# Start-up path reworked: rstd of the first two chunks moved from GpSimd to ScalarE and VectorE, and the PE's wait on the transposed xn split by halves

A Trainium2 kernel in raw Bass for eight cores, reviewed for correctness before it was run.

## The reference

~~~python
import numpy as np
import jax
import jax.numpy as jnp
def _softmax(x, axis=-1):
    return jax.nn.softmax(x, axis=axis)
def _gelu(x):
    return jax.nn.gelu(x, approximate=True)
def _silu(x):
    return jax.nn.silu(x)
def _sigmoid(x):
    return jax.nn.sigmoid(x)
def _layernorm(x, axis=-1, eps=1e-5):
    m = jnp.mean(x, axis=axis, keepdims=True)
    v = jnp.var(x, axis=axis, keepdims=True)
    return (x - m) / jnp.sqrt(v + eps)
def _scatter_add(tgt, idx, src, axis=0):
    return tgt.at[idx].add(src)
def _segment_sum(src, seg, n):
    return jax.ops.segment_sum(src, seg, n)
kernel_name = 'mk_recurrent_d1_jaxref_1024_83c431'
def setup_inputs(seed: int = 0):
    np.random.seed(seed)
    _w = jnp.asarray
    def _L0_attn_setup():
        import jax, jax.numpy as jnp
        import numpy as np
        D_MODEL = 1024
        NHEAD = 16
        HEAD_DIM = D_MODEL // NHEAD
        WINDOW = 128
        BATCH = 2
        SEQ = 4096
        def _sliding_window_attention(q, k, v, window):
            B, H, S, D = q.shape
            W = window
            nc = S // W
            qc = q.reshape(B, H, nc, W, D)
            kb = k.reshape(B, H, nc, W, D)
            vb = v.reshape(B, H, nc, W, D)
            kprev = jnp.pad(kb, ((0, 0), (0, 0), (1, 0), (0, 0), (0, 0)))[:, :, :-1]
            vprev = jnp.pad(vb, ((0, 0), (0, 0), (1, 0), (0, 0), (0, 0)))[:, :, :-1]
            k2 = jnp.concatenate([kprev, kb], axis=3)
            v2 = jnp.concatenate([vprev, vb], axis=3)
            scores = jnp.einsum('bhcid,bhcjd->bhcij', qc, k2) / jnp.sqrt(jnp.asarray(D, dtype=q.dtype))
            i = jnp.arange(W)[:, None]
            j = jnp.arange(2 * W)[None, :]
            band = (j >= i + 1) & (j <= i + W)
            c = jnp.arange(nc)[:, None, None]
            valid = band[None] & ((c > 0) | (j[None] >= W))
            neg_inf = jnp.asarray(-jnp.inf, dtype=scores.dtype)
            scores = jnp.where(valid[None, None], scores, neg_inf)
            attn = jax.nn.softmax(scores, axis=-1)
            out = jnp.einsum('bhcij,bhcjd->bhcid', attn, v2)
            return out.reshape(B, H, S, D)
        key = jax.random.key(seed)
        kx, kq, kk, kv, ko = jax.random.split(key, 5)
        scale = 0.02
        return {'x': jax.random.normal(kx, (BATCH, SEQ, D_MODEL), dtype=jnp.float32), 'Wq': jax.random.normal(kq, (D_MODEL, D_MODEL), dtype=jnp.float32) * scale, 'Wk': jax.random.normal(kk, (D_MODEL, D_MODEL), dtype=jnp.float32) * scale, 'Wv': jax.random.normal(kv, (D_MODEL, D_MODEL), dtype=jnp.float32) * scale, 'Wo': jax.random.normal(ko, (D_MODEL, D_MODEL), dtype=jnp.float32) * scale}
    _L0_attn_in = _L0_attn_setup()
    def _L0_ffn_setup():
        import jax, jax.numpy as jnp
        import numpy as np
        INT8_MAX = 127.0
        def _absmax_scale(x, axes):
            amax = jnp.max(jnp.abs(x), axis=axes, keepdims=True)
            return jnp.maximum(amax, 1e-12) / INT8_MAX
        key = jax.random.key(seed)
        k1, k2 = jax.random.split(key)
        lhs = jax.random.normal(k1, (4, 8192, 1024), dtype=jnp.float32)
        rhs = jax.random.normal(k2, (1024, 1024), dtype=jnp.float32)
        return {'lhs': lhs, 'rhs': rhs}
    _L0_ffn_in = _L0_ffn_setup()
    _d = {
        "L0_attn_x": _L0_attn_in["x"],
        "L0_attn_Wq": _L0_attn_in["Wq"],
        "L0_attn_Wk": _L0_attn_in["Wk"],
        "L0_attn_Wv": _L0_attn_in["Wv"],
        "L0_attn_Wo": _L0_attn_in["Wo"],
        "L0_ffn_rhs": _L0_ffn_in["rhs"],
    }
    _x0 = _d["L0_attn_x"]
    _d["L0_attn_x"] = jax.random.normal(jax.random.fold_in(jax.random.key(seed), 1), (16, 2048, 1024), dtype=_x0.dtype)
    del _x0
    return _d
def reference(L0_attn_x, L0_attn_Wq, L0_attn_Wk, L0_attn_Wv, L0_attn_Wo, L0_ffn_rhs):
    def _L0_attn_ref(x, Wq, Wk, Wv, Wo):
        import jax, jax.numpy as jnp
        import numpy as np
        D_MODEL = 1024
        NHEAD = 16
        HEAD_DIM = D_MODEL // NHEAD
        WINDOW = 128
        BATCH = 2
        SEQ = 4096
        def _sliding_window_attention(q, k, v, window):
            B, H, S, D = q.shape
            W = window
            nc = S // W
            qc = q.reshape(B, H, nc, W, D)
            kb = k.reshape(B, H, nc, W, D)
            vb = v.reshape(B, H, nc, W, D)
            kprev = jnp.pad(kb, ((0, 0), (0, 0), (1, 0), (0, 0), (0, 0)))[:, :, :-1]
            vprev = jnp.pad(vb, ((0, 0), (0, 0), (1, 0), (0, 0), (0, 0)))[:, :, :-1]
            k2 = jnp.concatenate([kprev, kb], axis=3)
            v2 = jnp.concatenate([vprev, vb], axis=3)
            scores = jnp.einsum('bhcid,bhcjd->bhcij', qc, k2) / jnp.sqrt(jnp.asarray(D, dtype=q.dtype))
            i = jnp.arange(W)[:, None]
            j = jnp.arange(2 * W)[None, :]
            band = (j >= i + 1) & (j <= i + W)
            c = jnp.arange(nc)[:, None, None]
            valid = band[None] & ((c > 0) | (j[None] >= W))
            neg_inf = jnp.asarray(-jnp.inf, dtype=scores.dtype)
            scores = jnp.where(valid[None, None], scores, neg_inf)
            attn = jax.nn.softmax(scores, axis=-1)
            out = jnp.einsum('bhcij,bhcjd->bhcid', attn, v2)
            return out.reshape(B, H, S, D)
        B, S, E = x.shape
        q = (x @ Wq.T).reshape(B, S, NHEAD, HEAD_DIM).transpose(0, 2, 1, 3)
        k = (x @ Wk.T).reshape(B, S, NHEAD, HEAD_DIM).transpose(0, 2, 1, 3)
        v = (x @ Wv.T).reshape(B, S, NHEAD, HEAD_DIM).transpose(0, 2, 1, 3)
        attn_out = _sliding_window_attention(q, k, v, WINDOW)
        attn_out = attn_out.transpose(0, 2, 1, 3).reshape(B, S, E)
        return attn_out @ Wo.T
    def _L0_ffn_ref(lhs, rhs):
        import jax, jax.numpy as jnp
        import numpy as np
        INT8_MAX = 127.0
        def _absmax_scale(x, axes):
            amax = jnp.max(jnp.abs(x), axis=axes, keepdims=True)
            return jnp.maximum(amax, 1e-12) / INT8_MAX
        lhs_scale = _absmax_scale(lhs, (2,))
        rhs_scale = _absmax_scale(rhs, (0,))
        q_lhs = jnp.clip(jnp.round(lhs / lhs_scale), -INT8_MAX, INT8_MAX).astype(jnp.int8)
        q_rhs = jnp.clip(jnp.round(rhs / rhs_scale), -INT8_MAX, INT8_MAX).astype(jnp.int8)
        acc = jax.lax.dot_general(q_lhs, q_rhs, (((2,), (0,)), ((), ())), preferred_element_type=jnp.int32)
        return acc.astype(jnp.float32) * lhs_scale * rhs_scale
    x = L0_attn_x
    xn = _layernorm(x, axis=-1)
    s = _L0_attn_ref(xn, L0_attn_Wq, L0_attn_Wk, L0_attn_Wv, L0_attn_Wo)
    g = _silu(_L0_ffn_ref(xn, L0_ffn_rhs))
    x = x + s * g
    return x
~~~

## The kernel before

This version passed the check below.

~~~python
import numpy as np
import ml_dtypes
import concourse.bass as bass
import concourse.mybir as mybir
from concourse.bass_utils import run_bass_kernel_spmd
from contextlib import ExitStack
F32 = mybir.dt.float32
BF16 = mybir.dt.bfloat16
AF = mybir.ActivationFunctionType
ALU = mybir.AluOpType
AX = mybir.AxisListType
MAGIC = 12582912.0
NC = 32
NSEQ = 16
D = 1024
VW = 16 * 65
XS, XR, QLR, VR, NSM, LAG = 4, 3, 7, 6, 8, 2
MEAN, VAR, VE, Y0, YT, RSTD, AMAX, MX, LSH, REC, SQN, BNS = 0, 1, 2, 3, 4, 5, 6, 7, 8, 9, 10, 12
SMW = 24
C_MAGIC, C_NHALF, C_RST, C_RAM, C_RSC, C_RS, SMT = 192, 194, 196, 204, 212, 224, 240
NPRE, NTL = 6, 2
PE_MASK = (0, 1, 2)
class Tokens:
    def __init__(self, named=None):
        self.count = {}
        self.named = named if named is not None else {}
        self.emit = named is not None
    def add(self, sem, n, tag):
        c = self.count.get(sem, 0) + n
        self.count[sem] = c
        if tag is not None:
            self.named[(sem, tag)] = c
def halves(k, *idx):
    return [(k, i, h) for i in idx for h in range(2)]
def slot_gaps(c):
    s = c // 2
    x = [("KQ"[c % 2 == 0], s + 1, g) for g in range(4)]
    v, f, o = halves("V", c + 2), halves("F", c - LAG), halves("O", c - LAG)
    if c < 2:
        v4, v5 = halves("V", 4), halves("V", 5)
        return ([halves("TX", 4, 5), v4, halves("TR", 0) + v5[:1], v5[1:] + halves("TR", 1)],
                [halves("TR", 2), halves("TR", 3), halves("TR", 4) + [("RS", 0, 0)], halves("TR", 5)])[c]
    if c == 2:
        return [f[:1] + x[:1] + halves("TR", 6), x[1:2] + halves("TR", 7) + [("RS", 0, 1)], f[1:] + x[2:3], x[3:]]
    if c == 3:
        return [f[:1] + x[:1], f[1:] + x[1:2], x[2:3] + halves("O", 0), x[3:] + halves("O", 1)]
    if c >= NC - 2:
        return [f[:1], f[1:], o[:1], o[1:]]
    return [f[:1] + x[:1], f[1:] + x[1:3], x[3:] + v[:1] + o[:1], v[1:] + o[1:]]
def last_groups():
    return [g for k in "FO" for g in halves(k, *range(NC - LAG, NC))]
def pe_order():
    one = lambda gs: [("G", [g], range(8)) for g in gs]
    ks = lambda k, s: [(k, s, g) for g in range(4)]
    q0, q1, k0, k1 = ks("Q", 0), ks("Q", 1), ks("K", 0), ks("K", 1)
    v0, v1 = halves("V", 0, 1), halves("V", 2, 3)
    each = lambda gs, steps: [("G", [g], steps) for g in gs]
    out = one(halves("TX", 0, 1)) + [("G", q0, range(4))] + one(halves("TX", 2, 3))
    out += [("G", q1, range(4)), ("G", q0 + q1, range(4, 6))] + each(q0 + q1, range(6, 8))
    out += [("G", k0, range(4)), ("G", k1, range(4))] + each(k0 + k1, range(4, 8)) + one(halves("TL", 0, 1))
    out += [("G", v0, range(4)), ("G", v1, range(4)), ("G", v0 + v1, range(4, 6))] + each(v0 + v1, range(6, 8))
    out.insert(-2, ("S", 0, 0))
    for c in range(NC):
        for b, gap in enumerate(slot_gaps(c)):
            if c or b:
                out.append(("S", c, b))
                out.append(("A", c, b - 1) if b else ("A", c - 1, 3))
            out += one(gap)
    return out + [("A", NC - 1, 3)] + one(last_groups())
def evacuator(g):
    k, i, h = g
    if k == "TX" and i >= 4:
        return "a"
    if k == "TR":
        return "av"[h == 0 and i >= 6]
    if k in ("TX", "TL"):
        return "av"[h == 0]
    if k in ("Q", "K"):
        return "av"[i == 1]
    return "v" if k in "FO" else "a"
def build():
    nc = bass.Bass("TRN2", target_bir_lowering=False)
    dram = lambda n, shp, dt, k="ExternalInput": nc.dram_tensor(n, shp, dt, kind=k).ap()
    x_h = dram("x", [NC * 128, D], F32)
    w_hs = [dram(n, [D, D], F32) for n in ("wqt", "wkt", "wvt", "wot")]
    rhst_h = dram("rhst", [D, D], F32)
    mask_h = dram("mask", [128, 256], BF16)
    bias_h = dram("bias", [128, 256], BF16)
    ident_h = dram("ident", [128, 128], BF16)
    y_h = dram("y", [NC * 128, D], F32, "ExternalOutput")
    order = pe_order()
    groups = list(dict.fromkeys(g for o in order if o[0] == "G" for g in o[1]))
    wide = halves("TX", 2, 3) + halves("V", 0, 1) + halves("TL", 0, 1) + [(k, 1, g) for k in "QK" for g in range(4)]
    early = [g for g in groups if g in wide]
    bank, before = {}, {}
    for r, gs in enumerate(([g for g in groups if g not in early], early)):
        for i, g in enumerate(gs):
            bank[g] = 4 * r + i % 4
            if i >= 4:
                before[g] = gs[i - 4]
    with ExitStack() as es:
        sb = lambda n, cols, dt: es.enter_context(nc.sbuf_tensor(n, [128, cols], dt))
        wq, wk, wv, wo = [sb(n, 8192, BF16) for n in ("wq", "wk", "wv", "wo")]
        qrhs = sb("qrhs", 8192, BF16)
        xs = [sb(f"xs{i}", 1024, F32) for i in range(XS)]
        xr = [sb(f"xr{i}", 1024, F32) for i in range(XR)]
        xnr = [sb(f"xnr{i}", 1024, BF16) for i in range(2)]
        qlr = [sb(f"qlr{i}", 1024, BF16) for i in range(2)]
        xnt = [sb(f"xnt{i}", 2048, BF16) for i in range(2)]
        qlt = [sb(f"qlt{i}", 1024, BF16) for i in range(QLR)]
        qt = [sb(f"qt{i}", 2048, BF16) for i in range(2)]
        kt = [sb(f"kt{i}", 2048, BF16) for i in range(2)]
        vv = [sb(f"vv{i}", VW, BF16) for i in range(VR)]
        ee = [sb(f"ee{i}", 1024, BF16) for i in range(4)]
        ao = [sb(f"ao{i}", 1024, BF16) for i in range(2)]
        aot = [sb(f"aot{i}", 1024, BF16) for i in range(2)]
        zb, tb = sb("zz", 1024, F32), sb("tt", 1024, F32)
        zz, tt = [[t[:, h * 512:(h + 1) * 512] for h in range(2)] for t in (zb, tb)]
        gg = [sb(f"gg{i}", 1024, F32) for i in range(2)]
        rsb = sb("rsb", 1024, F32)
        mask = sb("mask_s", 256, BF16)
        bias = sb("bias_s", 256, BF16)
        ones = sb("ones_s", 128, F32)
        ident = sb("ident_s", 128, BF16)
        sm = sb("sm", SMT, F32)
        ps = lambda n, cols: es.enter_context(nc.psum_tensor(n, [128, cols], F32))
        pj = [ps(f"pj{i}", 512) for i in range(4)]
        psc = ps("psc", 1024)
        pav = [ps(f"pav{i}", 512) for i in range(2)]
        banks = [p[:] for p in pj + pav] + [psc[:, 0:512], psc[:, 512:1024]]
        names = ["t", "a", "v", "p", "lm", "li", "lb", "stl"]
        names += [f"w{w}{k}" for w in "qkvo" for k in range(8)]
        names += [f"lx{i}" for i in range(XS)] + [f"lr{i}" for i in range(XR)] + [f"st{i}" for i in range(XR)]
        names += [f"{n}{i}" for n in ("txn", "tql", "tao") for i in range(2)]
        names += [f"rh{i}" for i in range(8)]
        S = {n: es.enter_context(nc.semaphore("s_" + n)) for n in names}
        nc.const_aps.register(F32, MAGIC, sm[:, C_MAGIC:C_MAGIC + 1])
        block = es.enter_context(nc.Block())
        tok = [Tokens()]
        def op(fn, sem=None, tag=None, n=1):
            if tok[0].emit:
                i = fn()
                if sem is not None:
                    i.then_inc(S[sem], n)
            if sem is not None:
                tok[0].add(sem, n, tag)
        def need(eng, sem, tag):
            if tok[0].emit:
                eng.wait_ge(S[sem], tok[0].named[(sem, tag)])
        def landed(eng, sem, nth):
            if tok[0].emit:
                eng.wait_ge(S[sem], 16 * (nth + 1))
        def own(eng, sem):
            if tok[0].emit:
                eng.wait_ge(S[sem], tok[0].count[sem])
        def col(c, k, n=1):
            b = (c % NSM) * SMW + k
            return sm[:, b:b + n]
        def view(t, off, *dims):
            return bass.AP(t, off, [[t.shape[1], 128]] + [list(d) for d in dims])
        stage = [t[:] for t in gg + [zb, tb] + xr + gg[:1]]
        rst_bf = [aot[1][:], aot[0][:]] + [t[:, 0:512].bitcast(BF16) for t in stage[1:7]]
        def emptied(eng, g):
            need(eng, evacuator(g), ("ev",) + g)
        def load_x(sync, c):
            if c >= XS:
                need(sync, "v", ("ql", c - XS))
            op(lambda: sync.dma_start(xs[c % XS][:], x_h[c * 128:(c + 1) * 128, :]), f"lx{c % XS}", c, 16)
        def load_xr(sync, c):
            if c >= XR:
                landed(sync, f"st{c % XR}", c // XR - 1)
            else:
                need(sync, "t", ("TR", 7, 1))
            op(lambda: sync.dma_start(xr[c % XR][:], x_h[c * 128:(c + 1) * 128, :]), f"lr{c % XR}", c, 16)
        def t_xn(sync, c):
            need(sync, "v", ("xn", c))
            sp = c // 2 - 2
            need(sync, "t", ("V", 2 * sp + 1, 1))
            need(sync, "t", ("K", sp, 3))
            o = view(xnt[(c // 2) % 2], (c % 2) * 128, (256, 8), (1, 128))
            op(lambda: sync.dma_start_transpose(o, view(xnr[c % 2], 0, (128, 8), (1, 128))), f"txn{c % 2}", c, 16)
        def t_ql(sync, c):
            need(sync, "v", ("ql", c))
            if c >= QLR:
                need(sync, "t", ("F", c - QLR, 1))
            op(lambda: sync.dma_start_transpose(view(qlt[c % QLR], 0, (128, 8), (1, 128)),
                                                view(qlr[c % 2], 0, (128, 8), (1, 128))), f"tql{c % 2}", c, 16)
        def t_ao(sync, c):
            need(sync, "v", ("norm", c, 3))
            need(sync, "t", ("O", c - 2, 1) if c >= 2 else ("TR", 1 - c, 1))
            op(lambda: sync.dma_start_transpose(view(aot[c % 2], 0, (128, 8), (1, 128)),
                                                view(ao[c % 2], 0, (128, 8), (1, 128))), f"tao{c % 2}", c, 16)
        def store(sync, c):
            need(sync, "p", ("add", c, 1))
            op(lambda: sync.dma_start(y_h[c * 128:(c + 1) * 128, :], xr[c % XR][:]), f"st{c % XR}", c, 16)
        def store_last(sync):
            c = NC - 1
            for h, sem in enumerate((f"st{c % XR}", "stl")):
                need(sync, "pv"[h], ("add", c, h))
                op(lambda h=h: sync.dma_start(y_h[c * 128:(c + 1) * 128, h * 512:(h + 1) * 512],
                                              xr[c % XR][:, h * 512:(h + 1) * 512]), sem, c, 16)
        def load_rh(sync, i):
            if i == 7:
                need(sync, "p", ("rcast", 0))
            op(lambda: sync.dma_start(stage[i], rhst_h[i * 128:(i + 1) * 128, :]), f"rh{i}", 0, 16)
        def emit_sync(sync):
            for c in range(4):
                load_x(sync, c)
            landed(sync, "wk5", 0)
            load_x(sync, 4)
            load_x(sync, 5)
            landed(sync, "wv6", 0)
            for i in range(4):
                load_rh(sync, i)
            load_x(sync, 6)
            for i in range(4, 8):
                load_rh(sync, i)
            load_x(sync, 7)
            t_ql(sync, 2)
            t_ql(sync, 3)
            t_ao(sync, 0)
            t_ql(sync, 4)
            t_ql(sync, 5)
            t_ao(sync, 1)
            t_xn(sync, 6)
            for c in range(3):
                load_xr(sync, c)
            load_x(sync, 8)
            t_xn(sync, 7)
            t_ql(sync, 6)
            t_ql(sync, 7)
            t_ao(sync, 2)
            for c in range(4, NC):
                t_ao(sync, c - 1)
                if c == 4:
                    store(sync, 0)
                store(sync, c - 3)
                if c < NC - 5:
                    load_x(sync, c + 5)
                if c < NC - 4:
                    t_xn(sync, c + 4)
                    t_ql(sync, c + 4)
                load_xr(sync, c - 1)
            t_ao(sync, NC - 1)
            for c in (NC - 3, NC - 2):
                if c == NC - 2:
                    load_xr(sync, NC - 1)
                store(sync, c)
            store_last(sync)
            for i in range(XR):
                landed(sync, f"st{i}", (NC - 1 - i) // XR)
            landed(sync, "stl", 0)
        def bn(v, c):
            landed(v, f"lx{c % XS}", c // XS)
            for h in range(2):
                op(lambda h=h: v.bn_stats(col(c, BNS + 6 * h, 6), xs[c % XS][:, h * 512:(h + 1) * 512]), "v")
            own(v, "v")
            op(lambda: v.bn_aggr(col(c, MEAN, 2), col(c, BNS, 12)), "v", ("bn", c))
        def ev_t(eng, g):
            k, i, h = g
            need(eng, "t", g)
            if k == "TX":
                if i >= 4:
                    need(eng, "t", ("V", 2 * (i // 2 - 2) + 1, 1))
                dst = view(xnt[(i // 2) % 2], (i % 2) * 128 + h * 1024, (256, 4), (1, 128))
            elif k == "TL":
                dst = view(qlt[i % QLR], h * 512, (128, 4), (1, 128))
            else:
                dst = view(qrhs, i * 128 + h * 4096, (1024, 4), (1, 128))
            src = banks[bank[g]][:, 0:256].bitcast(BF16).rearrange("p (k t) -> p k t", t=128)
            if evacuator(g) == "v":
                op(lambda: eng.tensor_copy(dst, src), "v", ("ev",) + g)
            else:
                op(lambda: eng.copy(dst, src), "a", ("ev",) + g)
        def xn(v, c):
            need(v, "p", ("rstd", {3: 2, 5: 4}.get(c, c)))
            if 2 <= c < NPRE + 2:
                need(v, "t", ("TX", c - 2, 1))
            elif c >= 2:
                landed(v, f"txn{c % 2}", (c - 2 - NPRE) // 2)
            op(lambda: v.tensor_scalar(xnr[c % 2][:], xs[c % XS][:], col(c, MEAN), col(c, RSTD),
                                       ALU.subtract, ALU.mult), "v", ("xn", c))
        def amax(v, c):
            need(v, "a", ("cen", c))
            op(lambda: v.reduce_max(col(c, AMAX), xs[c % XS][:], AX.X, apply_absolute_value=True), "v")
            need(v, "p", ("rstd", {3: 2, 5: 4}.get(c, c)))
            own(v, "v")
            op(lambda: v.tensor_scalar(col(c, MX), col(c, AMAX), col(c, RSTD), 1e-12, ALU.mult, ALU.max), "v")
            own(v, "v")
            op(lambda: v.reciprocal(col(c, REC), col(c, MX)), "v")
            op(lambda: v.tensor_scalar_mul(col(c, LSH), col(c, MX), 0.5 / 127.0), "v", ("lsh", c))
            own(v, "v")
            op(lambda: v.tensor_scalar(col(c, SQN), col(c, REC), -127.0, col(c, RSTD), ALU.mult, ALU.mult),
               "v", ("sq", c))
        def ql(v, c):
            need(v, "a", ("qp", c))
            if 2 <= c < NTL + 2:
                need(v, "t", ("TL", c - 2, 1))
            elif c >= 2:
                landed(v, f"tql{c % 2}", (c - 2 - NTL) // 2)
            op(lambda: v.tensor_scalar(qlr[c % 2][:], xs[c % XS][:], -MAGIC, None, ALU.add), "v", ("ql", c))
        def msk(v, c, b):
            need(v, "a", ("exp", c, b))
            if c == 3 and b == 0:
                landed(v, "lm", 0)
            e = ee[b]
            if c % NSEQ:
                a = view(e, 0, (256, 4), (1, 256))
                m = view(mask, 0, (0, 4), (1, 256))
            else:
                a = view(e, 128, (256, 4), (1, 128))
                m = view(mask, 128, (0, 4), (1, 128))
            op(lambda: v.tensor_tensor(a, a, m, ALU.mult), "v", ("mask", c, b))
        def norm(v, c, b):
            need(v, "t", ("A", c, b))
            if b == 0:
                if c >= 2:
                    landed(v, f"tao{c % 2}", c // 2 - 1)
            p = pav[b % 2]
            rc = sm[:, C_RS + 4 * (b % 2):C_RS + 4 * (b % 2) + 4]
            op(lambda: v.reciprocal(rc, view(p, 64, (66, 4))), "v")
            own(v, "v")
            op(lambda: v.tensor_tensor(view(ao[c % 2], b * 256, (64, 4), (1, 64)), view(p, 0, (66, 4), (1, 64)),
                                       bass.AP(sm, C_RS + 4 * (b % 2), [[SMT, 128], [1, 4], [0, 64]]), ALU.mult),
               "v", ("norm", c, b))
        def zev(v, c, h):
            need(v, "t", ("F", c, h))
            if c == 0:
                emptied(v, ("RS", 0, h))
            else:
                need(v, "v", ("g", c - 1, h))
            op(lambda: v.scalar_tensor_tensor(zz[h], banks[bank["F", c, h]], col(c, LSH),
                                              rsb[:, h * 512:(h + 1) * 512], ALU.mult, ALU.mult),
               "v", ("ev", "F", c, h))
        def gate(v, c, h):
            need(v, "a", ("tanh", c, h))
            g = gg[c % 2][:, h * 512:(h + 1) * 512]
            op(lambda: v.scalar_tensor_tensor(g, g, 1.0, zz[h], ALU.add, ALU.mult), "v", ("g", c, h))
        def t1(v, c, h):
            need(v, "t", ("O", c, h))
            need(v, "v", ("g", c, h))
            if c:
                need(v, "p", ("add", c - 1, h))
            op(lambda: v.tensor_tensor(tt[h], banks[bank["O", c, h]], gg[c % 2][:, h * 512:(h + 1) * 512],
                                       ALU.mult), "v", ("ev", "O", c, h))
        def add_last(v):
            c = NC - 1
            landed(v, f"lr{c % XR}", c // XR)
            own(v, "v")
            r = xr[c % XR][:, 512:1024]
            op(lambda: v.tensor_tensor(r, tt[1], r, ALU.add), "v", ("add", c, 1))
        def rabs(v, i):
            landed(v, f"rh{i}", 0)
            op(lambda: v.reduce_max(sm[:, C_RAM + i:C_RAM + i + 1], stage[i], AX.X,
                                    apply_absolute_value=True), "v")
        def rscale(v, i):
            ram, rsc, rst = [sm[:, o + i:o + i + 2] for o in (C_RAM, C_RSC, C_RST)]
            own(v, "v")
            op(lambda: v.tensor_scalar(ram, ram, 1e-12, None, ALU.max), "v")
            own(v, "v")
            op(lambda: v.reciprocal(rsc, ram), "v")
            op(lambda: v.tensor_scalar_mul(rst, ram, 1.0 / 127.0), "v")
            own(v, "v")
            op(lambda: v.tensor_scalar_mul(rsc, rsc, 127.0), "v", ("rsc", i))
        def rdiag(v, h):
            need(v, "v", ("rsc", 4 * h + 2))
            if h == 0:
                landed(v, "li", 0)
            op(lambda: v.tensor_tensor(view(rsb, h * 512, (128, 4), (1, 128)), view(ident, 0, (0, 4), (1, 128)),
                                       bass.AP(sm, C_RST + 4 * h, [[SMT, 128], [1, 4], [0, 128]]), ALU.mult),
               "v", ("rdiag", h))
        def evac_v(v, g):
            k, i, h = g
            if k in ("Q", "K"):
                need(v, "t", g)
                dst = (qt if k == "Q" else kt)[i % 2]
                op(lambda: v.tensor_copy(dst[:, h * 512:(h + 1) * 512], banks[bank[g]]), "v", ("ev",) + g)
            elif k == "F":
                zev(v, i, h)
            elif k == "O":
                t1(v, i, h)
            elif evacuator(g) == "v":
                ev_t(v, g)
        def emit_vector(v):
            op(lambda: v.memset(sm[:, C_MAGIC:C_MAGIC + 1], MAGIC), "v")
            op(lambda: v.memset(sm[:, C_NHALF:C_NHALF + 1], -0.5), "v", ("const", 0))
            op(lambda: v.memset(ones[:], 1.0), "v", ("const", 1))
            for i in range(VR):
                op(lambda i=i: v.memset(view(vv[i], 64, (65, 16)), 1.0), "v", ("ones", i))
            bn(v, 0)
            bn(v, 1)
            xn(v, 0)
            evac_v(v, ("TX", 0, 0))
            xn(v, 1)
            evac_v(v, ("TX", 1, 0))
            bn(v, 2)
            bn(v, 3)
            amax(v, 0)
            xn(v, 2)
            xn(v, 3)
            ql(v, 0)
            evac_v(v, ("TX", 2, 0))
            evac_v(v, ("TX", 3, 0))
            amax(v, 1)
            ql(v, 1)
            amax(v, 2)
            evac_v(v, ("Q", 1, 0))
            evac_v(v, ("Q", 1, 1))
            amax(v, 3)
            evac_v(v, ("Q", 1, 2))
            evac_v(v, ("Q", 1, 3))
            for g in range(4):
                evac_v(v, ("K", 1, g))
            evac_v(v, ("TL", 0, 0))
            evac_v(v, ("TL", 1, 0))
            bn(v, 4)
            bn(v, 5)
            ql(v, 2)
            ql(v, 3)
            xn(v, 4)
            xn(v, 5)
            amax(v, 4)
            amax(v, 5)
            rabs(v, 0)
            early = {(0, 0): [(rabs, 1), (rscale, 0), (rabs, 2), (rabs, 3), (rscale, 2)], (0, 1): [(rabs, 4)],
                     (0, 2): [(rabs, 5), (rscale, 4)], (0, 3): [(rabs, 6)], (1, 0): [(rabs, 7), (rscale, 6)]}
            extra = {(0, 2): [(rdiag, 0)], (0, 3): [(bn, 6)], (1, 0): [(rdiag, 1)], (1, 1): [(ql, 4)],
                     (1, 2): [(xn, 6), (ql, 5)], (1, 3): [(bn, 7)], (2, 0): [(amax, 6)], (2, 1): [(xn, 7)], (2, 2): [(ql, 6)], (2, 3): [(amax, 7)],
                     (3, 1): [(ql, 7)]}
            held, gates = None, []
            for c in range(NC):
                ln = 4 <= c < NC - 4
                for b, gap in enumerate(slot_gaps(c)):
                    if held:
                        evac_v(v, held)
                        if held[0] == "F":
                            gates.append(held[1:])
                        held = None
                    if b:
                        norm(v, c, b - 1)
                    elif c:
                        norm(v, c - 1, 3)
                    for f, i in early.get((c, b), []):
                        f(v, i)
                    if c not in PE_MASK:
                        msk(v, c, b)
                    if ln and b == 0:
                        bn(v, c + 4)
                    for g in gates:
                        gate(v, *g)
                    gates = []
                    for f, i in extra.get((c, b), []):
                        f(v, i)
                    if ln and b == 1:
                        xn(v, c + 4)
                    if ln and b == 2:
                        ql(v, c + 4)
                    todo = [g for g in gap if evacuator(g) == "v"]
                    if b == 3 and todo:
                        held = todo.pop()
                    for g in todo:
                        evac_v(v, g)
                        if g[0] == "F":
                            gates.append(g[1:])
                    if ln and b == 1:
                        amax(v, c + 4)
            evac_v(v, held)
            norm(v, NC - 1, 3)
            for c in range(NC - LAG, NC):
                for f in (zev, gate):
                    for h in range(2):
                        f(v, c, h)
            for c in range(NC - LAG, NC):
                for h in range(2):
                    t1(v, c, h)
            add_last(v)
        def cen(a, c):
            need(a, "v", ("bn", c))
            need(a, "v", ("xn", c))
            op(lambda: a.activation(xs[c % XS][:], xs[c % XS][:], AF.Identity, scale=-1.0, bias=col(c, MEAN)),
               "a", ("cen", c))
        def qp(a, c):
            need(a, "v", ("sq", c))
            op(lambda: a.activation(xs[c % XS][:], xs[c % XS][:], AF.Copy, scale=col(c, SQN), bias=MAGIC),
               "a", ("qp", c))
        def ev_qk(a, k, s, g):
            need(a, "t", (k, s, g))
            dst = (qt if k == "Q" else kt)[s % 2]
            op(lambda: a.copy(dst[:, g * 512:(g + 1) * 512], banks[bank[k, s, g]]), "a", ("ev", k, s, g))
        def ev_v(a, c, h):
            need(a, "t", ("V", c, h))
            if h == 0 and c < VR:
                need(a, "v", ("ones", c))
            op(lambda: a.copy(view(vv[c % VR], h * 8 * 65, (65, 8), (1, 64)),
                              banks[bank["V", c, h]].rearrange("p (n d) -> p n d", d=64)), "a", ("ev", "V", c, h))
        def ex(a, c, b):
            need(a, "t", ("S", c, b))
            if c:
                need(a, "t", ("A", c - 1, b))
            if c % NSEQ:
                o, i = ee[b][:], psc[:]
            else:
                o, i = view(ee[b], 128, (256, 4), (1, 128)), view(psc, 128, (256, 4), (1, 128))
            op(lambda: a.activation(o, i, AF.Exp, scale=0.125), "a", ("exp", c, b))
        def th(a, c, h):
            need(a, "v", ("ev", "F", c, h))
            if c == 0:
                need(a, "p", ("rcast", 7))
            if c >= 2:
                need(a, "v", ("ev", "O", c - 2, h))
            op(lambda: a.activation(gg[c % 2][:, h * 512:(h + 1) * 512], zz[h][:], AF.Tanh), "a", ("tanh", c, h))
        def evac_a(a, g):
            k, i, h = g
            if k in ("Q", "K"):
                ev_qk(a, *g)
            elif k == "V":
                ev_v(a, i, h)
            elif k == "RS":
                need(a, "t", g)
                op(lambda: a.copy(rsb[:, h * 512:(h + 1) * 512], banks[bank[g]]), "a", ("ev",) + g)
            elif evacuator(g) == "a":
                ev_t(a, g)
        def emit_scalar(a):
            op(lambda: a.dma_start(ident[:], ident_h[:]), "li", 0, 16)
            op(lambda: a.dma_start(bias[:], bias_h[:]), "lb", 0, 16)
            op(lambda: a.dma_start(mask[:], mask_h[:]), "lm", 0, 16)
            op(lambda: a.preload_act_table(AF.Exp))
            need(a, "v", ("const", 0))
            evac_a(a, ("TX", 0, 1))
            cen(a, 0)
            evac_a(a, ("TX", 1, 1))
            cen(a, 1)
            qp(a, 0)
            evac_a(a, ("TX", 2, 1))
            evac_a(a, ("TX", 3, 1))
            cen(a, 2)
            cen(a, 3)
            qp(a, 1)
            for g in range(4):
                ev_qk(a, "Q", 0, g)
            qp(a, 2)
            qp(a, 3)
            for g in range(4):
                ev_qk(a, "K", 0, g)
            evac_a(a, ("TL", 0, 1))
            evac_a(a, ("TL", 1, 1))
            cen(a, 4)
            cen(a, 5)
            for g in halves("V", 0, 1):
                evac_a(a, g)
            ex(a, 0, 0)
            for g in halves("V", 2, 3):
                evac_a(a, g)
            extra = {(0, 1): [(qp, 4)], (0, 2): [(qp, 5)], (1, 3): [(cen, 6)], (2, 1): [(qp, 6)], (2, 2): [(cen, 7)], (3, 0): [(qp, 7)]}
            tanhs = []
            for c in range(NC):
                ln = 4 <= c < NC - 4
                for b, gap in enumerate(slot_gaps(c)):
                    if c or b:
                        ex(a, c, b)
                    for g in tanhs:
                        th(a, *g)
                    if ln and b == 1:
                        cen(a, c + 4)
                    if ln and b == 2:
                        qp(a, c + 4)
                    for f, i in extra.get((c, b), []):
                        f(a, i)
                    for g in gap:
                        evac_a(a, g)
                    tanhs = [g[1:] for g in gap if g[0] == "F"]
            for g in last_groups():
                if g[0] == "F":
                    th(a, *g[1:])
        def group_steps(t, g):
            k, i, j = g
            p = banks[bank[g]]
            if k == "RS":
                yield [lambda: t.matmul(p, ones[:], rsb[:, j * 512:(j + 1) * 512], start=True, stop=True)]
            elif k[0] == "T":
                src = {"TX": xnr[i % 2], "TL": qlr[i % 2]}.get(k, rst_bf[i] if k == "TR" else None)
                o, n = p[:, 0:256].bitcast(BF16), 4
                yield [(lambda m=m: t.transpose(o[:, m * 128:(m + 1) * 128],
                                                src[:, (j * n + m) * 128:(j * n + m + 1) * 128], ident[:]))
                       for m in range(n)]
            elif k in "QK":
                w = wq if k == "Q" else wk
                for kc in range(8):
                    yield [(lambda kc=kc, m=m: t.matmul(
                        p[:, m * 256:(m + 1) * 256],
                        w[:, kc * 1024 + (2 * j + m) * 128:kc * 1024 + (2 * j + m + 1) * 128],
                        xnt[i % 2][:, kc * 256:(kc + 1) * 256],
                        start=(kc == 0 and m == 0), stop=(kc == 7), skip_group_check=True)) for m in range(2)]
            else:
                src, off, step, w = {"V": (xnt[(i // 2) % 2], (i % 2) * 128, 256, wv), "F": (qlt[i % QLR], 0, 128, qrhs),
                                     "O": (aot[i % 2], 0, 128, wo)}[k]
                for kc in range(8):
                    yield [lambda kc=kc: t.matmul(p[:], src[:, off + kc * step:off + kc * step + 128],
                                                  w[:, kc * 1024 + j * 512:kc * 1024 + (j + 1) * 512],
                                                  start=(kc == 0), stop=(kc == 7))]
        def pe_ready(t, g):
            k, i, j = g
            if g in before:
                emptied(t, before[g])
            if k == "TX" and j == 0:
                if i == 0:
                    landed(t, "li", 0)
                need(t, "v", ("xn", i))
            if k == "TL" and j == 0:
                need(t, "v", ("ql", i))
            if k == "TR" and j == 0:
                need(t, "p", ("rcast", i))
            if k == "RS":
                need(t, "v", ("rdiag", j))
            chunks = [2 * i, 2 * i + 1] if k in "QK" else [i] if k == "V" else []
            for c in chunks if j == 0 else []:
                if c < NPRE:
                    for h in range(2):
                        emptied(t, ("TX", c, h))
                else:
                    landed(t, f"txn{c % 2}", (c - NPRE) // 2)
            if k == "F":
                if j == 0 and i >= NTL:
                    landed(t, f"tql{i % 2}", (i - NTL) // 2)
                for h in range(2):
                    if j == 0 and i < NTL:
                        emptied(t, ("TL", i, h))
                    if i == 0:
                        emptied(t, ("TR", 4 * j + 3, h))
            if k == "O" and j == 0:
                landed(t, f"tao{i % 2}", i // 2)
                if i == 0:
                    for kc in range(8):
                        landed(t, f"wo{kc}", 0)
        def pe_groups(t, gs, ks):
            w = gs[0][0].lower()
            arriving = gs[0][1] < (4 if w == "v" else 2) and w in "qkv"
            steps = [list(group_steps(t, g)) for g in gs]
            for kc in ks:
                if arriving:
                    landed(t, f"w{w}{kc}", 0)
                for g, st in zip(gs, steps):
                    if kc >= len(st):
                        continue
                    if kc == 0:
                        pe_ready(t, g)
                    for n, f in enumerate(st[kc]):
                        last = kc == len(st) - 1 and n == len(st[kc]) - 1
                        op(f, "t" if last else None, g)
        def pe_scores(t, c, b):
            if b:
                need(t, "a", ("exp", c, b - 1))
            elif c:
                need(t, "a", ("exp", c - 1, 3))
            else:
                for g in early[-4:]:
                    emptied(t, g)
            if b == 0 and c % 2 == 0:
                for k in "QK":
                    emptied(t, (k, c // 2, 3))
            s, o = c // 2, (c % 2) * 128
            todo = []
            if c in PE_MASK:
                if c == 0 and b == 0:
                    landed(t, "lb", 0)
                p0 = 128 * (c % NSEQ == 0)
                for r in range(2):
                    todo.append(lambda r=r: t.matmul(view(psc, r * 512 + p0, (256, 2), (1, 256 - p0)), ident[:],
                                                     view(bias, p0, (0, 2), (1, 256 - p0)), start=True, stop=False,
                                                     skip_group_check=True))
            for m in (2 * b, 2 * b + 1):
                for part in range(2):
                    if part == 0 and c % NSEQ == 0:
                        continue
                    kk, ko = (kt[s % 2], o) if part else ((kt[s % 2], 0) if c % 2 else (kt[(s + 1) % 2], 128))
                    for r in range(2):
                        rows = slice(r * 64, r * 64 + 64)
                        q0 = r * 512 + (m % 2) * 256 + part * 128
                        todo.append(lambda m=m, kk=kk, ko=ko, rows=rows, q0=q0: t.matmul(
                            psc[:, q0:q0 + 128], kk[rows, m * 256 + ko:m * 256 + ko + 128],
                            qt[s % 2][rows, m * 256 + o:m * 256 + o + 128], start=c not in PE_MASK, stop=True,
                            skip_group_check=c in PE_MASK))
            for n, f in enumerate(todo):
                op(f, "t" if n == len(todo) - 1 else None, ("S", c, b))
        def pe_av(t, c, b):
            if c in PE_MASK:
                need(t, "a", ("exp", c, b))
            else:
                need(t, "v", ("mask", c, b))
            if b >= 2:
                need(t, "v", ("norm", c, b - 2))
            elif c:
                need(t, "v", ("norm", c - 1, b + 2))
            if b == 0:
                need(t, "a", ("ev", "V", c, 1))
            e, p = ee[b], pav[b % 2]
            todo = []
            for n in range(4):
                h = 4 * b + n
                e0 = (h % 2) * 512 + (n // 2) * 256
                vc = vv[c % VR][:, h * 65:h * 65 + 65]
                vp = vv[(c - 1) % VR][:, h * 65:h * 65 + 65]
                out = p[:, n * 66:n * 66 + 65]
                both = c % NSEQ != 0
                if both:
                    todo.append(lambda out=out, e0=e0, vp=vp: t.matmul(out, e[:, e0:e0 + 128], vp,
                                                                      start=True, stop=False))
                todo.append(lambda out=out, e0=e0, vc=vc, both=both: t.matmul(
                    out, e[:, e0 + 128:e0 + 256], vc, start=not both, stop=True))
            for n, f in enumerate(todo):
                op(f, "t" if n == len(todo) - 1 else None, ("A", c, b))
        def emit_tensor(t):
            for o in order:
                if o[0] == "G":
                    pe_groups(t, o[1], o[2])
                elif o[0] == "S":
                    pe_scores(t, o[1], o[2])
                else:
                    pe_av(t, o[1], o[2])
        def rstd(p, c, n=1):
            need(p, "v", ("bn", c + n - 1))
            if c == 0:
                need(p, "v", ("const", 0))
            f = lambda k: bass.AP(sm, (c % NSM) * SMW + k, [[SMT, 128], [SMW, n]])
            nh = bass.AP(sm, C_NHALF, [[SMT, 128], [0, n]])
            op(lambda: p.tensor_scalar(f(VE), f(VAR), 1e-5, 1.0, ALU.add, ALU.mult), "p")
            own(p, "p")
            op(lambda: p.tensor_tensor(f(Y0), f(VE), nh, ALU.pow), "p")
            own(p, "p")
            op(lambda: p.tensor_tensor(f(YT), f(Y0), f(VE), ALU.mult), "p")
            own(p, "p")
            op(lambda: p.tensor_tensor(f(YT), f(YT), f(Y0), ALU.mult), "p")
            own(p, "p")
            op(lambda: p.tensor_scalar(f(YT), f(YT), -0.5, 1.5, ALU.mult, ALU.add), "p")
            own(p, "p")
            op(lambda: p.tensor_tensor(f(RSTD), f(YT), f(Y0), ALU.mult), "p", ("rstd", c))
        def add(p, c, h):
            need(p, "v", ("ev", "O", c, h))
            if h == 0:
                landed(p, f"lr{c % XR}", c // XR)
            r = xr[c % XR][:, h * 512:(h + 1) * 512]
            op(lambda: p.tensor_tensor(r, tt[h], r, ALU.add), "p", ("add", c, h))
        def rq_p(p, i):
            need(p, "v", ("rsc", i - i % 2))
            st = stage[i]
            op(lambda: p.tensor_scalar(st, st, sm[:, C_RSC + i:C_RSC + i + 1], MAGIC, ALU.mult, ALU.add),
               "p", ("rq", i))
        def rcast(p, i):
            own(p, "p")
            op(lambda: p.tensor_scalar(rst_bf[i], stage[i], -MAGIC, 1.0, ALU.add, ALU.mult),
               "p", ("rcast", i))
        def load_w(p, w, rows):
            t, src = (wq, wk, wv, wo)[w], w_hs[w]
            for kc in rows:
                op(lambda kc=kc: p.dma_start(t[:, kc * 1024:(kc + 1) * 1024], src[kc * 128:(kc + 1) * 128, :]),
                   f"w{'qkvo'[w]}{kc}", 0, 16)
        def emit_gpsimd(p):
            landed(p, "lx0", 0)
            load_w(p, 0, range(2))
            rstd(p, 0)
            rstd(p, 1)
            load_w(p, 0, range(2, 8))
            rstd(p, 2, 2)
            load_w(p, 1, range(8))
            load_w(p, 2, range(8))
            rstd(p, 4, 2)
            for i in range(8):
                rq_p(p, i)
                rcast(p, i)
                if i == 5:
                    rstd(p, 6)
                    load_w(p, 3, range(4))
            rstd(p, 7)
            load_w(p, 3, range(4, 8))
            held = None
            for c in range(3, NC):
                for b, gap in enumerate(slot_gaps(c)):
                    todo = [held] if held else []
                    held = None
                    for g in gap:
                        if g[0] == "O":
                            todo.append(g)
                    if b == 3:
                        held = todo.pop()
                    if b == 0 and 4 <= c < NC - 4:
                        for g in todo:
                            add(p, *g[1:])
                        rstd(p, c + 4)
                        todo = []
                    for g in todo:
                        add(p, *g[1:])
            add(p, *held[1:])
            for g in last_groups()[2 * LAG:-1]:
                add(p, *g[1:])
        programs = [emit_sync, emit_vector, emit_scalar, emit_tensor, emit_gpsimd]
        for f in programs:
            f(None)
        tok[0] = Tokens(tok[0].named)
        @block.sync
        def _(sync):
            emit_sync(sync)
        @block.vector
        def _(vector):
            emit_vector(vector)
        @block.scalar
        def _(scalar):
            emit_scalar(scalar)
        @block.tensor
        def _(tensor):
            emit_tensor(tensor)
        @block.gpsimd
        def _(gpsimd):
            emit_gpsimd(gpsimd)
    return nc
_NC_CACHE = [None]
def kernel(L0_attn_x, L0_attn_Wq, L0_attn_Wk, L0_attn_Wv, L0_attn_Wo, L0_ffn_rhs):
    x = np.ascontiguousarray(np.asarray(L0_attn_x, dtype=np.float32)).reshape(8, NC * 128, D)
    tr = lambda w: np.ascontiguousarray(np.asarray(w, dtype=np.float32).T)
    bf = ml_dtypes.bfloat16
    jj = np.arange(128)[:, None]
    ii = np.arange(128)[None, :]
    shared = {
        "wqt": tr(L0_attn_Wq), "wkt": tr(L0_attn_Wk), "wvt": tr(L0_attn_Wv), "wot": tr(L0_attn_Wo),
        "rhst": tr(L0_ffn_rhs),
        "mask": np.concatenate([jj > ii, jj <= ii], axis=1).astype(bf),
        "bias": np.where(np.concatenate([jj > ii, jj <= ii], axis=1), 0.0, -1e30).astype(bf),
        "ident": np.eye(128).astype(bf),
    }
    if _NC_CACHE[0] is None:
        _NC_CACHE[0] = build()
    in_maps = [{"x": x[i], **shared} for i in range(8)]
    res = run_bass_kernel_spmd(_NC_CACHE[0], in_maps, core_ids=list(range(8)))
    out = np.stack([np.asarray(r["y"]) for r in res.results], axis=0)
    return out.reshape(16, 2048, 1024).astype(np.float32)
~~~

## The change

The change shortens the start of the kernel. For chunks 0 and 1, 1/sqrt(var + eps) comes from a ScalarE `Sqrt`, a VectorE reciprocal and one Newton step, so the first normalisations no longer depend on small GpSimd operations and GpSimd can issue all the `wq` loads at once. The projections also begin once the first half of each transposed chunk has left PSUM. They wait for the second half only at contraction step 4, where it is first read.

~~~diff
--- before.py
+++ after.py
@@ -14,11 +14,11 @@
 NSEQ = 16
 D = 1024
 VW = 16 * 65
 XS, XR, QLR, VR, NSM, LAG = 4, 3, 7, 6, 8, 2
-MEAN, VAR, VE, Y0, YT, RSTD, AMAX, MX, LSH, REC, SQN, BNS = 0, 1, 2, 3, 4, 5, 6, 7, 8, 9, 10, 12
+MEAN, VAR, VE, Y0, YT, RSTD, AMAX, MX, LSH, REC, SQN, SD, BNS = 0, 1, 2, 3, 4, 5, 6, 7, 8, 9, 10, 11, 12
 SMW = 24
-C_MAGIC, C_NHALF, C_RST, C_RAM, C_RSC, C_RS, SMT = 192, 194, 196, 204, 212, 224, 240
+C_MAGIC, C_NHALF, C_RST, C_RAM, C_RSC, C_RS, C_EPS, SMT = 192, 194, 196, 204, 212, 224, 232, 240
 NPRE, NTL = 6, 2
 PE_MASK = (0, 1, 2)
 class Tokens:
     def __init__(self, named=None):
@@ -271,10 +271,23 @@
             if evacuator(g) == "v":
                 op(lambda: eng.tensor_copy(dst, src), "v", ("ev",) + g)
             else:
                 op(lambda: eng.copy(dst, src), "a", ("ev",) + g)
+        def rstd_v(v, c):
+            own(v, "v")
+            op(lambda: v.tensor_scalar(col(c, VE), col(c, VAR), 1e-5, 1.0, ALU.add, ALU.mult), "v")
+            need(v, "a", ("root", c))
+            op(lambda: v.reciprocal(col(c, Y0), col(c, SD)), "v")
+            own(v, "v")
+            op(lambda: v.tensor_scalar(col(c, YT), col(c, Y0), col(c, Y0), col(c, VE), ALU.mult, ALU.mult), "v")
+            own(v, "v")
+            op(lambda: v.tensor_scalar(col(c, YT), col(c, YT), -0.5, 1.5, ALU.mult, ALU.add), "v")
+            own(v, "v")
+            op(lambda: v.tensor_tensor(col(c, RSTD), col(c, YT), col(c, Y0), ALU.mult), "v", ("rstd", c))
+        def scaled(v, c):
+            need(v, "v" if c < 2 else "p", ("rstd", {3: 2, 5: 4}.get(c, c)))
         def xn(v, c):
-            need(v, "p", ("rstd", {3: 2, 5: 4}.get(c, c)))
+            scaled(v, c)
             if 2 <= c < NPRE + 2:
                 need(v, "t", ("TX", c - 2, 1))
             elif c >= 2:
                 landed(v, f"txn{c % 2}", (c - 2 - NPRE) // 2)
@@ -282,9 +295,9 @@
                                        ALU.subtract, ALU.mult), "v", ("xn", c))
         def amax(v, c):
             need(v, "a", ("cen", c))
             op(lambda: v.reduce_max(col(c, AMAX), xs[c % XS][:], AX.X, apply_absolute_value=True), "v")
-            need(v, "p", ("rstd", {3: 2, 5: 4}.get(c, c)))
+            scaled(v, c)
             own(v, "v")
             op(lambda: v.tensor_scalar(col(c, MX), col(c, AMAX), col(c, RSTD), 1e-12, ALU.mult, ALU.max), "v")
             own(v, "v")
             op(lambda: v.reciprocal(col(c, REC), col(c, MX)), "v")
@@ -382,15 +395,18 @@
             elif evacuator(g) == "v":
                 ev_t(v, g)
         def emit_vector(v):
             op(lambda: v.memset(sm[:, C_MAGIC:C_MAGIC + 1], MAGIC), "v")
+            op(lambda: v.memset(sm[:, C_EPS:C_EPS + 1], 1e-5), "v")
             op(lambda: v.memset(sm[:, C_NHALF:C_NHALF + 1], -0.5), "v", ("const", 0))
             op(lambda: v.memset(ones[:], 1.0), "v", ("const", 1))
             for i in range(VR):
                 op(lambda i=i: v.memset(view(vv[i], 64, (65, 16)), 1.0), "v", ("ones", i))
             bn(v, 0)
+            rstd_v(v, 0)
             bn(v, 1)
             xn(v, 0)
+            rstd_v(v, 1)
             evac_v(v, ("TX", 0, 0))
             xn(v, 1)
             evac_v(v, ("TX", 1, 0))
             bn(v, 2)
@@ -473,8 +489,11 @@
             for c in range(NC - LAG, NC):
                 for h in range(2):
                     t1(v, c, h)
             add_last(v)
+        def root(a, c):
+            need(a, "v", ("bn", c))
+            op(lambda: a.activation(col(c, SD), col(c, VAR), AF.Sqrt, bias=sm[:, C_EPS:C_EPS + 1]), "a", ("root", c))
         def cen(a, c):
             need(a, "v", ("bn", c))
             need(a, "v", ("xn", c))
             op(lambda: a.activation(xs[c % XS][:], xs[c % XS][:], AF.Identity, scale=-1.0, bias=col(c, MEAN)),
@@ -523,10 +542,13 @@
         def emit_scalar(a):
             op(lambda: a.dma_start(ident[:], ident_h[:]), "li", 0, 16)
             op(lambda: a.dma_start(bias[:], bias_h[:]), "lb", 0, 16)
             op(lambda: a.dma_start(mask[:], mask_h[:]), "lm", 0, 16)
+            op(lambda: a.preload_act_table(AF.Sqrt))
+            need(a, "v", ("const", 0))
+            root(a, 0)
+            root(a, 1)
             op(lambda: a.preload_act_table(AF.Exp))
-            need(a, "v", ("const", 0))
             evac_a(a, ("TX", 0, 1))
             cen(a, 0)
             evac_a(a, ("TX", 1, 1))
             cen(a, 1)
@@ -614,10 +636,9 @@
                 need(t, "v", ("rdiag", j))
             chunks = [2 * i, 2 * i + 1] if k in "QK" else [i] if k == "V" else []
             for c in chunks if j == 0 else []:
                 if c < NPRE:
-                    for h in range(2):
-                        emptied(t, ("TX", c, h))
+                    emptied(t, ("TX", c, 0))
                 else:
                     landed(t, f"txn{c % 2}", (c - NPRE) // 2)
             if k == "F":
                 if j == 0 and i >= NTL:
@@ -631,8 +652,14 @@
                 landed(t, f"tao{i % 2}", i // 2)
                 if i == 0:
                     for kc in range(8):
                         landed(t, f"wo{kc}", 0)
+        def pe_half(t, g):
+            k, i, j = g
+            chunks = [2 * i, 2 * i + 1] if k in "QK" else [i]
+            for c in chunks if j == 0 else []:
+                if c < NPRE:
+                    emptied(t, ("TX", c, 1))
         def pe_groups(t, gs, ks):
             w = gs[0][0].lower()
             arriving = gs[0][1] < (4 if w == "v" else 2) and w in "qkv"
             steps = [list(group_steps(t, g)) for g in gs]
@@ -643,8 +670,10 @@
                     if kc >= len(st):
                         continue
                     if kc == 0:
                         pe_ready(t, g)
+                    if kc == 4 and g[0] in "QKV":
+                        pe_half(t, g)
                     for n, f in enumerate(st[kc]):
                         last = kc == len(st) - 1 and n == len(st[kc]) - 1
                         op(f, "t" if last else None, g)
         def pe_scores(t, c, b):
@@ -718,10 +747,8 @@
                 else:
                     pe_av(t, o[1], o[2])
         def rstd(p, c, n=1):
             need(p, "v", ("bn", c + n - 1))
-            if c == 0:
-                need(p, "v", ("const", 0))
             f = lambda k: bass.AP(sm, (c % NSM) * SMW + k, [[SMT, 128], [SMW, n]])
             nh = bass.AP(sm, C_NHALF, [[SMT, 128], [0, n]])
             op(lambda: p.tensor_scalar(f(VE), f(VAR), 1e-5, 1.0, ALU.add, ALU.mult), "p")
             own(p, "p")
@@ -755,12 +782,10 @@
                 op(lambda kc=kc: p.dma_start(t[:, kc * 1024:(kc + 1) * 1024], src[kc * 128:(kc + 1) * 128, :]),
                    f"w{'qkvo'[w]}{kc}", 0, 16)
         def emit_gpsimd(p):
             landed(p, "lx0", 0)
-            load_w(p, 0, range(2))
-            rstd(p, 0)
-            rstd(p, 1)
-            load_w(p, 0, range(2, 8))
+            need(p, "v", ("const", 0))
+            load_w(p, 0, range(8))
             rstd(p, 2, 2)
             load_w(p, 1, range(8))
             load_w(p, 2, range(8))
             rstd(p, 4, 2)
~~~

## The check

The check is the build for the chip, then a run in the instruction-level simulator with its race detector on. The run must end, and the outputs must be finite and agree with the reference within bounds. The ways it can end:

A. it passes
B. a data race: two accesses to the same memory (SBUF, PSUM or DRAM) that nothing orders, a PSUM bank conflict among them
C. a semaphore race: a wait that different increments can meet, or an increment or clear that is not ordered with a wait and can change what the wait sees
D. deadlock or hang: instructions wait on each other for ever, whether the build finds the cycle, the simulator stops, or the run times out
E. NaN or inf turns up in an output or on the way
F. wrong values: finite, but they differ from the reference by more than the check allows
G. a read of memory that was never written or still holds another tile's data, or an access out of bounds
H. the build refuses the kernel: no space, an operand or instruction that the hardware rules do not allow, or a check of the builder such as low-precision accumulation
I. the chip stops the program with an error

## The review, before the run

**Cycle between VectorE and ScalarE (the new dependency).** VectorE runs `bn(v, 0)`, `rstd_v(v, 0)`, `bn(v, 1)`, `xn(v, 0)`, `rstd_v(v, 1)`. ScalarE runs `root(a, 0)` and `root(a, 1)` before any evacuation. `root(0)` needs `("bn", 0)`, which precedes the wait in `rstd_v(0)`. `root(1)` needs `("bn", 1)`, issued before `rstd_v(1)` waits. ScalarE then reaches `evac_a(a, ("TX", 0, 1))`, which needs PE, which needs only `xn(0)` and `ident`. There is no cycle.

**Counts.** `root` adds two increments at the head of `a`, and `rstd_v` adds five per chunk to `v`. Waits use tokens recorded by the dry pass over the same emitters, so every later target shifts with them. Only VectorE increments `v` and only ScalarE increments `a`. The `p` tokens `("rstd", 0)` and `("rstd", 1)` are gone. Their only readers, `xn` and `amax`, go through `scaled`, which uses `v` for c < 2 and `p` otherwise.

**Ordering inside `rstd_v`.** The first `own` covers `bn_aggr` before VAR is read. `need(v, "a", ("root", c))` covers SD. The `own` after the reciprocal covers VE and Y0. Two more cover YT before each reuse. RSTD is read only after `scaled`. No same-engine read-after-write is left without a wait.

**Columns of `sm`.** SD = 11 sits between SQN = 10 and BNS = 12..23 within SMW = 24. C_RS occupies 224..231, so C_EPS = 232 is free and below SMT = 240. The eps memset precedes `("const", 0)`, which ScalarE waits on before `root`, so it is written before it is read.

Slot 0 returns at c = 8. Pool then writes VE, Y0, YT and RSTD after `need(p, "v", ("bn", c + n - 1))`. That is later in `v` than all of `rstd_v(0)`, so the new cross-engine write-after-write is ordered. ScalarE's read of VAR finished before VectorE passed its `root` wait.

**GpSimd constants.** The `const` wait moved to the start of `emit_gpsimd`, so C_NHALF is covered for `rstd(p, 2, 2)`. That call needs `bn` 3, which VectorE issues before `xn(2)` asks for the result.

**Split PE wait (least trusted place).** TX half h writes `xnt` from `(i % 2) * 128 + h * 1024` with four steps of 256, which is exactly kc = 4h..4h+3. `pe_ready` waits for half 0 at kc = 0, and `pe_half` for half 1 at kc = 4. Both do so only for j = 0, so j = 0 must be issued first.

- Q0: `("G", q0, range(4))` uses only half 0. In `("G", q0 + q1, range(4, 6))` the j = 0 group of each pair leads at kc = 4.
- K0 and K1: kc = 4 is reached through `each(...)`, with j = 0 first.
- V0 to V3 follow the same pattern. V4, V5, Q2 and K2 run whole groups with j = 0 first.

While PE reads a chunk's half 0, which lies in columns 0..1023, ScalarE may write that chunk's half 1 only from 1024 up, so these two touch disjoint bytes. `g[0] in "QKV"` matches none of TX, TL, TR, RS, F or O.

**PSUM.** Bank reuse has its own wait, `emptied(t, before[g])`. Q(0,1) on bank 1 still waits for TX(0,1), and Q(0,3) on bank 3 for TX(1,1). Nothing relied on the removed wait. The rewrite of `xnt[0]` by TX 4 and 5 still waits for V(1,1), the last reader in PE order.

**Numerics and operand rules.** Y0 ≈ 1/sqrt(ve) followed by y0(1.5 − 0.5·y0²·ve) is the correct Newton step, and it repairs the table error of Sqrt. The ScalarE page of the Trainium skill warns about the Rsqrt and Reciprocal activations; this code uses Sqrt with VectorE's reciprocal, as that page recommends. The two pointer scalars are both fp32, and the bias is a [128,1] fp32 operand. The Exp table is preloaded after both roots, before the first Exp or Tanh. What remains is how the builder treats a second `preload_act_table`.

Chances: A 0.89, B 0.03, C 0.01, D 0.02, E 0.01, F 0.01, G 0.01, H 0.02, I 0.00.

Forecast: A.

## The result

The version passed the check. It also gave the right result on a Trainium2 chip.

## An earlier try

An earlier version of this change failed with a data race:

~~~text
RaceCondition: Single-core race (core 0)
READ(sm) without proper synchronization with prior op WRITE(sm) which is DVE instruction #13, but this READ is only synchronized with DVE instructions through #12.
Prior Instruction I-552 : DVE BNStatsAggregate out=[dt.float32@sm_set:[[240, 128], [1, 2]]] in=[dt.float32@sm_set+12:[[240, 128], [1, 12]]]  update:S[s_v]++1
Current Instruction I-553 : DVE TensorScalarPtr out=[dt.float32@sm_set+2:[[240, 128], [1, 1]]] in=[dt.float32@sm_set+1:[[240, 128], [1, 1]], 0.00001, 1] op0=AluOpType.add reverse0=False op1=AluOpType.mult reverse1=False apply_transpose=False is_tensor_scalar_addr=False is_scalar_tensor_tensor=False is_tensor_tensor_scan=False negate_second_output=False  update:S[s_v]++1
~~~

From that version to this one:

~~~diff
--- before.py
+++ after.py
@@ -273,6 +273,7 @@
             else:
                 op(lambda: eng.copy(dst, src), "a", ("ev",) + g)
         def rstd_v(v, c):
+            own(v, "v")
             op(lambda: v.tensor_scalar(col(c, VE), col(c, VAR), 1e-5, 1.0, ALU.add, ALU.mult), "v")
             need(v, "a", ("root", c))
             op(lambda: v.reciprocal(col(c, Y0), col(c, SD)), "v")
~~~

## Why

The evidence decides one place directly. The earlier try lacked only the `own(v, "v")` at the head of `rstd_v` and failed there; with that line the version passes.

**VAR inside `rstd_v`.** Count the VectorE increments of `v`:

- Four memsets (MAGIC, EPS, NHALF, `ones`) make 1 to 4, and the six `vv` memsets make 5 to 10.
- The two `bn_stats` of chunk 0 are 11 and 12, and its `bn_aggr` is 13.

The message's "DVE instruction #13" is therefore `bn(v, 0)`'s aggregate. The wait that stopped at 12 is the `own` inside `bn`, placed before that aggregate. The next instruction reads VAR to form VE.

`need(v, "a", ("root", c))` comes one instruction too late to help, since it guards only the reciprocal. In the passing version the new `own` waits for 13 before VAR is read.

Chunk 1 has the same shape. `rstd_v(v, 0)` takes 14 to 18, `bn(v, 1)` takes 19 to 21, and `xn(v, 0)` takes 22. Without the line, VectorE would have waited only through 20 while reading what 21 wrote. The tool reported only chunk 0, so chunk 1's case was not run.

In-order issue is no substitute. The Trainium skill's "VectorE: DVE Perf Modes" records stale same-engine reads on trn2 when no semaphore separates two consecutive operations.

**SD, Y0, YT.** SD is written by ScalarE and read after the `root` wait. Each later `own` covers VE and Y0, then YT, then YT again. Dropping one would leave the same kind of race (not run).

**Waits between VectorE and ScalarE.** `("bn", 1)` is issued after `rstd_v(v, 0)`, whose wait `root(a, 0)` meets, and before `rstd_v(v, 1)` waits. Both roots precede every ScalarE evacuation and need only VectorE, so nothing closes a cycle.

**Eps.** `sm[:, C_EPS:C_EPS + 1]` is covered by `("const", 0)`, which is count 3. It is covered again by `root`'s wait for `("bn", c)`, at 13 or more.

**Half of `xnt`.** Most groups are protected twice. At kc = 0 the bank wait of Q(0,1) is for TX(0,1), and that of Q(0,3) is for TX(1,1). Q1 has the same pairing with TX(2,1) and TX(3,1). K0, K1 and V0 to V3 follow in PE order.

V(4,0) is the exception. Its bank was last held by TX(4,0), and the bank wait on TX(4,1) belongs to V(4,1), which comes after it. At kc = 4, V(4,0) reads `xnt[0]` from column 1024, which TX(4,1) fills. Only `emptied(t, ("TX", c, 1))` in `pe_half` orders that read. Leaving `pe_half` out would race there (not run).

**Columns and slot reuse.** SD = 11 and C_EPS = 232 are free. Slot 0 returns at chunk 8, where Pool waits for `("bn", 8)`, which is after all of `rstd_v(v, 0)` in VectorE's order.

**Numerics.** A relative error e in Y0 leaves about 1.5·e² after the Newton step. Even Sqrt's 65536-ULP generation budget, about 0.8 %, becomes about 1e-4. The check passed; whether it would pass without the step was not run.

**Not settled.** No run isolates the split PE wait, the eps constant or the table order. Their explanations rest on reading the code. No timing is shown.

## On a chip

The chip run gave the right result, so the two table preloads and the `Sqrt` worked there at least once. A simulator pass alone would leave that open: the Trainium skill's "ScalarE: Activation LUTs" says an activation missing from the active table set writes a wrong result without a fault. A single right result on the chip does not prove every ordering; nothing shown covers repeated runs.

## The review in hindsight

The forecast of A was right. The deciding step was "The first `own` covers `bn_aggr` before VAR is read." That is exactly the line whose absence made the earlier try race. The review also gave what each later `own` covers.

One step could have been sharper. The split PE wait was named least trusted and checked as a class: "V4, V5, Q2 and K2 run whole groups with j = 0 first." The bank waits that the review lists for Q(0,1) and Q(0,3) already order the second half for chunks 0 and 1. Following the bank sequence to chunk 4 shows V(4,0) as the group where `pe_half` alone holds the order. The conclusion stands, but the one place that truly depends on the new wait was not singled out.

The remaining doubt, "how the builder treats a second `preload_act_table`", was fair to leave open from the code and was settled by the runs.

## What to carry to other kernels

When small dependent operations move onto another engine, check the first instruction of the moved chain against the last write of its input, even if both now sit on the same engine. A wait placed before the producer's last instruction does not cover that instruction, and a wait placed later in the chain does not reach back. Count the semaphore: here the read needed 13 and had 12.
